# A change to a kernel

A Trainium2 kernel in raw Bass. Each change is traced through the code before it is run; then its result is given, and at the end why.

## The inputs

From the reference program:

~~~python
kernel_name = 'mk_adj_resnorm_d4_adj_r2_ce3f48'
~~~

The reference program's inputs, by name, type and shape:

~~~text
x: float32 [5120, 64]
adj: float32 [5120, 5120]
L0_gnn_W_u: float32 [64, 64]
L0_gnn_diag_u: float32 [2048]
L0_gnn_par_u: float32 [2]
L0_gnn_W_i: float32 [64, 64]
L0_gnn_diag_i: float32 [3072]
L0_gnn_par_i: float32 [2]
L0_gnn_ln_gamma: float32 [64]
L0_gnn_ln_beta: float32 [64]
L2_gnn_W: float32 [128, 64]
L2_gnn_b: float32 [64]
L3_gnn_weight: float32 [4, 64, 64]
L3_gnn_bias: float32 [64]
~~~

## The kernel

This version passes the check below. Parts that the changes do not touch are left out, as marked.

~~~python
from contextlib import ExitStack
import concourse.bass as bass
from concourse import mybir
F32 = mybir.dt.float32
ALU = mybir.AluOpType
ACT = mybir.ActivationFunctionType
AX = mybir.AxisListType
P = 128
LN_EPS = 1e-5
L2_EPS = 1e-12
def build(nc, x, adj, w_u, diag_u, par_u, w_i, diag_i, par_i, gamma, beta, l2_w, l2_b, l3_w, l3_b, out):
    N, F = x.shape
    BLK = 512
    NB = N // BLK
    TB = BLK // P
    NT = N // P
    UB = diag_u.shape[0] // BLK
    UT = UB * TB
    SWEEPS = 6
    HEAD = (0,) + (SWEEPS - 1) * (2,)
    SLOW_ENDS = (1, 2)
    QUICK_ENDS = (3, 4)
    REACH = 12
    HOLD, HELD = (3, 5), 3
    HT = TB // 2
    RING, NAT, NAT_FAR = 12, 6, 2
    SLOTS = 16
    BLOCKS = NB * NB
    COLUMN = NB // 2
    assert NB % 2 == 0 and RING >= NB + 2 and RING + NAT - NAT_FAR == SLOTS
    at_dram = nc.dram_tensor("a_transposed", [NB, NB, P, TB * BLK], F32, kind="Internal").ap()
# ... lines 32 to 35 left out
    with ctx:
        def sb(name, shape, dt=F32):
            return ctx.enter_context(nc.sbuf_tensor(name, shape, dt))
        def pb(name):
            return ctx.enter_context(nc.psum_tensor(name, [P, BLK], F32))
        def sem(name):
            return ctx.enter_context(nc.semaphore(name))
        blk = sb("blk", [P, SLOTS, TB, BLK])
        rows = sb("rows", [P, NT, F])
        part = sb("part", [P, N])
        row_part = sb("row_part", [P, NT, NB])
        inv_deg = sb("inv_deg", [P, NT])
        u_rows = sb("u_rows", [P, TB, F])
        u_turned = sb("u_turned", [P, BLK])
        x_turned = u_turned[0:F, :]
        ta, tb_, tc, centred = (sb(f"temp{k}", [P, TB, F]) for k in range(4))
        stats = sb("stats", [P, TB, nc.vector.BN_STATS_DIM])
        mean_var = sb("mean_var", [P, TB, nc.vector.BN_AGGR_DIM])
        row_sum = sb("row_sum", [P, TB])
        power_in = sb("power_in", [P, TB])
        power_out = sb("power_out", [P, TB])
        ident = sb("ident", [P, P])
        ident2 = sb("ident2", [P, F])
        w0 = sb("w0", [P, 2, F])
        first_copy = sb("first_copy", [P, 1])
        w2x = sb("w2x", [P, 2, F])
        w3x = sb("w3x", [P, 2, F])
        x_close = sb("x_close", [P, TB, F])
        twice = sb("twice", [P, 2, F])
        wide = sb("wide", [P, 2, 2, F])
        diag_flat = sb("diag_flat", [NT, P])
        diag = sb("diag", [P, NT])
        par = sb("par", [P, 2, 2])
        par_prod = sb("par_prod", [P, 2])
        vec = sb("vec", [P, 4, F])
        minus_half = sb("minus_half", [P, TB])
        with nc.sbuf_tensor("nat_far", [P, NAT_FAR, TB, BLK], F32) as nat_far, \
                nc.sbuf_tensor("e", [P, NT, F], F32) as e_rows:
            pass
        vectors = sb("vectors", [P, NT, 2, F])
        base = sb("base", [P, NT, F])
        ps_t = [pb(f"ps_turn{k}") for k in range(TB)]
        ps_u = [pb(f"ps_u{k}") for k in range(2)]
        ps_h = [pb(f"ps_h{k}") for k in range(2)]
        back_halves = [ps[:, :].rearrange("p (t h f) -> p t f h", t=TB, h=2) for ps in ps_u]
        ps_both = ps_u
        ps_own = [ps_h, [ps_u[0], ps_t[2]]]
        yw = [[ps_t[n][:, :].rearrange("p (t k f) -> p t k f", t=TB, k=2)[:, :, k, :] for k in range(2)]
              for n in range(2)]
        yw_wide = [ps_t[n][:, :].rearrange("p (t g) -> p t g", t=TB) for n in range(2)]
        y_halves = [ps_t[n][:, :].rearrange("p (t h f) -> p t f h", t=TB, h=2) for n in range(2)]
        ps_xt = ps_t[3]
        xw = [ps_t[2][:, 0:HT * P].rearrange("p (t f) -> p t f", t=HT),
              ps_t[3][:, HT * P:TB * P].rearrange("p (t f) -> p t f", t=HT)]
        x_in_turned = [u_turned[:, 0:HT * P], part[:, 0:HT * P]]
        xw_even = ps_u[1][:, 0:HT * F].rearrange("p (t f) -> p t f", t=HT)
        xw_odd = [ps[:, HT * P:HT * P + HT * F].rearrange("p (t f) -> p t f", t=HT) for ps in ps_h]
        consts_loaded = sem("consts_loaded")
        par_loaded = sem("par_loaded")
        weights_loaded = sem("weights_loaded")
# ... lines 96 to 110 left out
        u_ready = sem("u_ready")
# ... lines 112 to 114 left out
        multiplied = sem("multiplied")
        h_added = sem("h_added")
        last_h_done = sem("last_h_done")
        hy_ready = sem("hy_ready")
        raw_loaded = [sem(f"raw_loaded{k}") for k in range(SLOTS)]
        block_done = sem("block_done")
# ... lines 121 to 124 left out
        y_back = sem("y_back")
        y_used = sem("y_used")
        var_ready = sem("var_ready")
        pow_ready = sem("pow_ready")
        rows_ready = sem("rows_ready")
        out_ready = sem("out_ready")
        stored = sem("stored")
        block = ctx.enter_context(nc.Block())
        N_CONSTS, N_X_LOADS, N_WEIGHTS = 4, 3, 20
        N_ROOTS = 6 * NB
        BASES = (1, 2)
        def at(s, r):
            return NB - 1 - r if s % 2 == 0 else r
        BOTH, END, BEGIN = range(3)
        blocks = []
        after, mid, ahead = {}, {}, {}
        def then(what, s, r, where=None):
            after.setdefault(len(blocks), []).append((what, s, r))
            if where is not None:
                where.setdefault(len(blocks), []).append((what, s, r))
        for s in range(SWEEPS):
            head = HEAD[s]
# ... lines 147 to 156 left out
            else:
                def diagonal(rows):
                    for r in rows:
                        blocks.append((s, r, r, BEGIN))
                        then("keep", s, r)
# ... lines 162 to 165 left out
                for r in range(head + 1, NB):
                    blocks += [(s, r, q, BOTH) for q in range(r - 1)]
                    if r % 2 == 1 and head + 2 < r < NB - 1:
                        diagonal(late)
                        late = []
                    blocks += [(s, r, r - 1, BOTH)]
                    then("turn", s, r, mid)
                    late.append(r)
                diagonal(late[:-1])
            after_head = HEAD[s + 1]
            blocks += [(s + 1, r, q, END) for r in range(after_head, 1, -1) for q in range(1, r)]
            blocks += [(s, NB - 1, NB - 1, BEGIN)]
            then("keep", s, NB - 1)
            then("turn", s + 1, 0, mid)
            blocks += [(s + 1, r, 0, END) for r in range(after_head, 0, -1)]
            for r in range(1, after_head + 1):
                then("turn", s + 1, r, ahead if s + 1 < SWEEPS - 1 else mid)
        turn_at = {(s, r): b for b, events in after.items() for what, s, r in events if what == "turn"}
        for s in BASES:
            for r in range(NB):
                if r < 4:
                    b = turn_at[s, 4] + 1 + 2 * r
                elif r < NB - 2:
                    b = turn_at[s, r + 1] + 3
                elif r == NB - 2:
                    b = turn_at[s, NB - 1]
                else:
                    b = turn_at[s + 1, 0] - 1
# ... lines 194 to 202 left out
        def opens(b):
            return group[b] not in group[:b]
        def closes(b):
            return group[b] not in group[b + 1:]
        in_both = [(s, r) for s in range(1, SWEEPS - 1) for r in range(HEAD[s] + 1, NB)]
        def n_kept(s, r):
            return sum(k <= (s, r) for k in in_both)
        def nat_slot(n):
            return RING + n % NAT if n % NAT < NAT - NAT_FAR else None
        def nat(n):
            return nat_far[:, n % NAT - (NAT - NAT_FAR)] if nat_slot(n) is None else blk[:, nat_slot(n)]
# ... lines 214 to 216 left out
        for b, (s, r, q, which) in enumerate(blocks):
# ... lines 218 to 245 left out
        def raw(slot):
            return blk[:, slot]
        def half(k):
            return slice(k % 2 * F, (k % 2 + 1) * F)
        def y_parts(s, r):
            return slice(0, P) if s == SWEEPS - 1 or r <= HEAD[s] else half(s - 1)
        @block.sync
        def _(sp):
            for n in range(BLOCKS):
# ... lines 255 to 261 left out
                if n == 0:
                    sp.dma_start(rows[:, 0:4 * TB, :], x_rows[:, 0:4 * TB, :]).then_inc(x_first_loaded, 16)
                    sp.dma_start(par[:, 0, :], par_u.partition_broadcast(P)).then_inc(par_loaded, 16)
                    sp.dma_start(par[:, 1, :], par_i.partition_broadcast(P)).then_inc(par_loaded, 16)
                if n == 1:
                    sp.dma_start(rows[:, 4 * TB:NT, :], x_rows[:, 4 * TB:NT, :]).then_inc(x_loaded, 16)
                    for h in range(2):
                        sp.dma_start(w0[half(h), 1, :], w_i).then_inc(x_loaded, 16)
            n_there = [0] * RING
            def wait_stored(n):
                if n_there[n % RING] < n // RING + 1:
                    n_there[n % RING] = n // RING + 1
                    sp.wait_ge(at_stored[n % RING], 16 * n_there[n % RING])
            for (i, j), slot, b in loads:
# ... lines 276 to 278 left out
                if b >= 0:
                    sp.wait_ge(block_done, b + 1)
                elif slot < RING:
                    sp.wait_ge(multiplied, left_turned[slot] + 1)
# ... lines 283 to 295 left out
        def _(pool):
            nc.gpsimd.memset(ident[:, :], 0.0).then_inc(ident_ready, 1)
            pool.wait_ge(ident_ready, 1)
            nc.gpsimd.affine_select(out=ident[:, :], in_=ident[:, :], compare_op=ALU.not_equal, fill=1.0,
                                    base=0, pattern=[[-1, P]], channel_multiplier=1).then_inc(ident_ready, 1)
            with pool.Fori(0, N_ROOTS) as n:
                pool.wait_ge(var_ready, n + 1)
                nc.gpsimd.tensor_tensor(power_out[:, :], power_in[:, :], minus_half[:, :], ALU.pow)\
                    .then_inc(pow_ready, 1)
        @block.scalar
        def _(act):
            def const(dst, src, loaded=consts_loaded):
                act.dma_start(dst, src).then_inc(loaded, 16)
            const(diag_flat[0:UT, :], diag_u.rearrange("(t p) -> t p", p=P))
            const(diag_flat[UT:NT, :], diag_i.rearrange("(t p) -> t p", p=P))
            for h in range(2):
                const(w0[half(h), 0, :], w_u)
            act.wait_ge(ident_ready, 2)
            nc.scalar.activation(first_copy[:, :], ident[:, 0:1], ACT.Copy)
            def load_rows_of_l0():
                for k, v in enumerate((gamma, beta, l2_b, l3_b)):
                    const(vec[:, k, :], v.partition_broadcast(P), weights_loaded)
            def load_x_weights():
                for h in range(2):
                    const(w2x[half(h), 0, :], l2_w[0:F, :], weights_loaded)
                    const(w2x[half(h), 1, :], l2_w[F:2 * F, :], weights_loaded)
                    const(w3x[half(h), 0, :], l3_w[0], weights_loaded)
                    const(w3x[half(h), 1, :], l3_w[2], weights_loaded)
            def load_turn_weights():
                for h in range(2):
                    const(twice[half(h), 0, :], l2_w[F:2 * F, :], weights_loaded)
                    const(twice[half(h), 1, :], l3_w[3], weights_loaded)
                    for k in range(2):
                        const(wide[half(h), k, 1, :], l3_w[k + 1], weights_loaded)
            def store(n):
                j, i = divmod(n, NB)
                act.wait_ge(at_evacuated, TB * (n + 1))
                act.dma_start(at_dram[i, j], blk[:, n % RING].rearrange("p t n -> p (t n)"))\
                    .then_inc(at_stored[n % RING], 16)
# ... lines 335 to 352 left out
            def keep_own(b, s, r):
                act.wait_ge(block_done, b)
                act.wait_ge(y_back, NB * s + r + 1)
                i = at(s, r)
                parts = half(s - 1) if (s, r) in in_both else slice(0, P)
                nc.scalar.activation(part[parts, i * BLK:(i + 1) * BLK], ps_own[s == 0][r % 2][parts, :],
                                     ACT.Copy).then_inc(own_copied, 1)
# ... lines 360 to 375 left out
        def _(pe):
            pe.wait_ge(ident_ready, 2)
            def turn_diag():
                pe.wait_ge(consts_loaded, 16 * N_CONSTS)
                pe.matmul(ps_u[1][:, 0:NT], diag_flat[:, :], ident[0:NT, 0:NT], start=True, stop=True)\
                    .then_inc(diag_turned, 1)
            def turn_x_in(i):
                pe.wait_ge(x_first_loaded, 16)
                if i > 3:
                    pe.wait_ge(x_loaded, 16 * N_X_LOADS)
                if i > 1:
                    pe.wait_ge(xw_used, i - 1)
                for u in range(HT):
                    mm = pe.transpose(ps_h[i % 2][:, u * P:(u + 1) * P],
                                      rows[:, i * TB + 2 * u:i * TB + 2 * u + 2, :].rearrange("p t f -> p (t f)"),
                                      ident[:, :])
                mm.then_inc(xt_ready, 1)
            def times_w(i):
                pe.wait_ge(xt_copied, i + 1)
                if i > 0:
                    pe.wait_ge(xw_used, i)
                for t in range(TB):
                    xw_t = (xw_even if t % 2 == 0 else xw_odd[i % 2])[:, t // 2, :]
                    mm = pe.matmul(xw_t, x_in_turned[i % 2][half(t), t // 2 * P:(t // 2 + 1) * P],
                                   w0[half(t), int(i >= UB), :], start=True, stop=True)
                mm.then_inc(xw_ready, 1)
            def turn_block(n):
                pe.wait_ge(nat_loaded[n % NAT], 16 * (n // NAT + 1))
                for t in range(TB):
                    if n > 0:
                        pe.wait_ge(at_evacuated, TB * (n - 1) + t + 1)
                    for c in range(TB):
                        mm = pe.transpose(ps_t[t][:, c * P:(c + 1) * P], nat(n)[:, c, t * P:(t + 1) * P],
                                          ident[:, :])
                    mm.then_inc(turned, 1)
            def u_part(n):
                j, i = divmod(n, NB)
                pe.wait_ge(nat_loaded[n % NAT], 16 * (n // NAT + 1))
                if j == 0:
                    pe.wait_ge(e_ready, i + 1)
                elif j > 1 and i == 0:
                    pe.wait_ge(u_ready, j - 1)
                for c in range(TB):
                    mm = pe.matmul(ps_u[j % 2][half(c), :], e_rows[:, i * TB + c, :], nat(n)[:, c, :],
                                   start=i == 0 and c < 2, stop=i == NB - 1 and c >= TB - 2)
                mm.then_inc(u_added, 1)
            def u_turn_back(j):
                pe.wait_ge(u_copied, j + 1)
                for t in range(TB):
                    mm = pe.transpose(ps_u[j % 2][:, t * P:(t + 1) * P], u_turned[:, t * P:(t + 1) * P], ident[:, :])
                mm.then_inc(u_back, 1)
            def h_part(n):
                pe.wait_ge(u_ready, n // NB + 1)
                pe.wait_ge(at_evacuated, TB * (n + 1))
                if n > 1:
                    pe.wait_ge(h_added, n - 1)
                for t in range(TB):
                    mm = pe.matmul(ps_h[n % 2][half(t), :], u_rows[:, t, :], blk[:, n % RING, t, :],
                                   start=t < 2, stop=t >= TB - 2)
                mm.then_inc(multiplied, 1)
            turn_block(0)
            turn_diag()
# ... lines 438 to 453 left out
            for p in range(COLUMN, BLOCKS // 2):
                u_part(2 * p)
                u_part(2 * p + 1)
                if p % COLUMN == 0:
                    u_turn_back(p // COLUMN - 1)
                turn_block(2 * p)
                turn_block(2 * p + 1)
                h_part(2 * p - NB)
                h_part(2 * p + 1 - NB)
            u_turn_back(NB - 1)
            pe.wait_ge(u_ready, NB)
            as_it_is = ident2[:, :]
            TURN = (None, as_it_is, twice[:, 0, :], wide[:, 0].rearrange("p k f -> p (k f)"),
                    wide[:, 1].rearrange("p k f -> p (k f)"), twice[:, 1, :])
            def turn(s, r):
                i, n = at(s, r), NB * s + r
                if r > 0:
                    pe.wait_ge(y_added, (NB - 1) * (s - 1) + r)
                else:
                    pe.wait_ge(own_copied, NB * s)
                    if n_kept(s - 1, NB - 1) > 0:
                        pe.wait_ge(own_added, n_kept(s - 1, NB - 1))
                pe.wait_ge(y_used, n - 1)
                if s == 1:
                    for t in range(TB):
                        mm = pe.transpose(ps_t[n % 2][:, t * P:(t + 1) * P],
                                          part[:, i * BLK + t * P:i * BLK + (t + 1) * P], ident[:, :])
                    mm.then_inc(y_back, 1)
                    return
                dst = yw_wide[n % 2] if s in (3, 4) else yw[n % 2][0]
                for t in range(TB):
                    mm = pe.matmul(dst[:, t, :], part[:, i * BLK + t * P:i * BLK + (t + 1) * P],
                                   TURN[s], start=True, stop=True)
                mm.then_inc(y_back, 1)
            def turn_x(s, r):
                m = NB * (s - BASES[0]) + r
                pe.wait_ge(x_closed, m + 1)
                if m > 0:
                    pe.wait_ge(xt_copied, NB * s + r)
                    pe.wait_ge(xw_used, NB * s + r)
                else:
                    pe.wait_ge(own_copied, NB)
                for u in range(HT):
                    mm = pe.transpose(ps_xt[:, u * P:(u + 1) * P],
                                      x_close[:, 2 * u:2 * u + 2, :].rearrange("p t f -> p (t f)"), ident[:, :])
                mm.then_inc(xt_ready, 1)
            def times_x(s, r):
                pe.wait_ge(xt_copied, NB * s + r + 1)
                weights = w2x[:, :, :].rearrange("p k f -> p (k f)") if s == 1 else w3x[:, 0, :]
                for t in range(TB):
                    mm = pe.matmul(xw[t % 2][:, t // 2, 0:(2 if s == 1 else 1) * F],
                                   u_turned[half(t), t // 2 * P:(t // 2 + 1) * P],
                                   weights[half(t)], start=True, stop=True)
                mm.then_inc(xw_ready, 1)
            DO = {"turn": turn, "turn_x": turn_x, "times_x": times_x}
            def multiply_block(b):
                for what, s, r in ahead.get(b, ()):
                    DO[what](s, r)
                s, r, q, which = blocks[b]
                if load_no[span_of[b]] > 0:
                    pe.wait_ge(raw_loaded[slot_of[span_of[b]]], 16 * load_no[span_of[b]])
                if which != BEGIN:
                    pe.wait_ge(rows_ready, NB * s - q)
                if which != END:
                    pe.wait_ge(rows_ready, NB * s + q + 1)
                start, stop = opens(b), closes(b)
                if start and group[b][0] == "own":
                    if NB * s + r > 1:
                        pe.wait_ge(own_copied, NB * s + r - 1)
                        n_added = n_kept(s, r - 2) if r > 1 else n_kept(s - 1, NB - 2 + r)
                        if n_added > 0:
                            pe.wait_ge(own_added, n_added)
                elif start:
                    ps, pr = (s, r - 2) if r > 2 else (s - 1, NB - (2 if r == 2 else 1))
                    if ps > 0:
                        pe.wait_ge(y_added, (NB - 1) * (ps - 1) + pr)
                        if n_kept(ps, pr) > 0:
                            pe.wait_ge(kept, n_kept(ps, pr))
                    elif r == 2:
                        pe.wait_ge(own_copied, NB - 1)
                bank = ps_own[s == 0][r % 2] if which == BEGIN else ps_both[r % 2]
                tiles = raw(slot_of[span_of[b]])
                for t in range(TB):
                    if t == HT:
                        for what, s_then, r_then in mid.get(b, ()):
                            DO[what](s_then, r_then)
                    vs = vectors[:, at(s, q) * TB + t]
                    first, last = start and t == 0, stop and t == TB - 1
                    if which == BOTH:
                        left, acc = vs.rearrange("p h f -> p (h f)"), bank[:, :]
                    else:
                        k = s - 1 if which == END else s
                        left = vs[:, k % 2, :]
                        acc = bank[half(t), :]
                        first, last = start and t < 2, stop and t >= TB - 2
                    mm = pe.matmul(acc, left, tiles[:, t, :], start=first, stop=last)
                mm.then_inc(block_done, 1)
            def last_h_part(e):
                if e < 2:
                    pe.wait_ge(h_added, BLOCKS - NB + e - 1)
                else:
                    pe.wait_ge(hy_ready, e - 1)
                for t in range(TB):
                    mm = pe.matmul(ps_h[e % 2][half(t), :], u_rows[:, t, :],
                                   blk[:, (BLOCKS - 1 - e) % RING, t, :],
                                   start=t < 2, stop=t >= TB - 2)
                mm.then_inc(last_h_done, 1)
            row_0 = [[b for b in range(len(blocks)) if blocks[b][0] == 0 and blocks[b][1] == r]
                     for r in range(NB - 2)]
            pe.wait_ge(at_evacuated, TB * BLOCKS)
            last_h_part(0)
            for e in range(NB):
                i = NB - 1 - e
                pe.wait_ge(hy_ready, e + 1)
                if e > 1:
                    pe.wait_ge(y_used, e - 1)
                for t in range(TB):
                    mm = pe.transpose(ps_t[e % 2][:, t * P:(t + 1) * P],
                                      part[:, i * BLK + t * P:i * BLK + (t + 1) * P], ident[:, :])
                mm.then_inc(y_back, 1)
                for k in range(1 if e == 0 else e + 2, min(e + 3, NB)):
                    last_h_part(k)
                for b in row_0[e - 1] if 1 <= e <= NB - 2 else ():
                    multiply_block(b)
            for b in range(len(row_0) * (len(row_0) + 1) // 2, len(blocks)):
                multiply_block(b)
            for what, s, r in mid.get(len(blocks), ()):
                DO[what](s, r)
        @block.vector
        def _(dve):
            V = nc.vector
# ... lines 585 to 593 left out
            dve.drain()
            def by_pairs(t):
                return t[:, :, :].rearrange("p (t k) f -> p k t f", k=2)
            def copy_x_in(i):
                dve.wait_ge(xt_ready, i + 1)
                if i > 1:
                    dve.wait_ge(xw_ready, i - 1)
                V.tensor_copy(x_in_turned[i % 2], ps_h[i % 2][:, 0:HT * P]).then_inc(xt_copied, 1)
            def make_e(i):
                tiles = slice(i * TB, (i + 1) * TB)
                dve.wait_ge(xw_ready, i + 1)
                diag_i = diag[:, tiles].rearrange("p (t k) -> p k t", k=2)
                for k in range(2):
                    V.tensor_tensor(by_pairs(ta)[:, k], (xw_even, xw_odd[i % 2])[k],
                                    diag_i[:, k].unsqueeze(2).broadcast_to([P, HT, F]), ALU.mult)
                dve.drain().then_inc(xw_used, 1)
                V.tensor_tensor(e_rows[:, tiles, :], rows[:, tiles, :], ta[:, :, :], ALU.add).then_inc(e_ready, 1)
                dve.drain()
            def add_h(n):
                cols = slice(n % NB * BLK, (n % NB + 1) * BLK)
                dve.wait_ge(multiplied, n + 1)
                if n < NB:
                    V.tensor_copy(part[:, cols], ps_h[n % 2][:, :]).then_inc(h_added, 1)
                else:
                    V.tensor_tensor(part[:, cols], part[:, cols], ps_h[n % 2][:, :], ALU.add)\
                        .then_inc(h_added, 1)
            def copy_u(j):
                dve.wait_ge(u_added, NB * (j + 1))
                V.tensor_copy(u_turned[:, :], ps_u[j % 2][:, :]).then_inc(u_copied, 1)
            def copy_u_rows(j):
                dve.wait_ge(u_back, j + 1)
                V.reduce_sum(u_rows[:, :, :], back_halves[j % 2], AX.X).then_inc(u_ready, 1)
            def sum_rows(n):
                j, i = divmod(n, NB)
                dve.wait_ge(nat_loaded[n % NAT], 16 * (n // NAT + 1))
                V.reduce_sum(row_part[:, i * TB:(i + 1) * TB, j], nat(n), AX.X).then_inc(nat_summed, 1)
            copy_x_in(0)
            copy_x_in(1)
            make_e(0)
            make_e(1)
            for p in range(COLUMN):
                later = [i for i in (2 * p + 2, 2 * p + 3) if i < NB]
                sum_rows(2 * p)
# ... lines 637 to 642 left out
            for p in range(COLUMN, BLOCKS // 2):
                sum_rows(2 * p)
                sum_rows(2 * p + 1)
                if p % COLUMN == 0:
                    copy_u_rows(p // COLUMN - 1)
                if p % COLUMN == COLUMN - 1:
                    copy_u(p // COLUMN)
                add_h(2 * p - NB)
                add_h(2 * p + 1 - NB)
            copy_u_rows(NB - 1)
            roots = [0]
            def ask_root():
                dve.drain().then_inc(var_ready, 1)
                roots[0] += 1
                return roots[0]
            def over_rows(v):
                return v.unsqueeze(2).broadcast_to([P, TB, F])
            def vec_rows(k):
                return vec[:, k, :].unsqueeze(1).broadcast_to([P, TB, F])
            def rows_of(t, i):
                return t[:, i * TB:(i + 1) * TB]
            def vectors_of(k, i):
                return rows_of(vectors, i)[:, :, k % 2, :]
            def moments(src):
                for t in range(TB):
                    V.bn_stats(stats[:, t, :], src[:, t, :])
                dve.drain()
                for t in range(TB):
                    V.bn_aggr(mean_var[:, t, :], stats[:, t, :])
                dve.drain()
            def norm(src, dst, meanwhile=None):
                moments(src)
                V.tensor_scalar(power_in[:, :], mean_var[:, :, 1], LN_EPS, None, ALU.add)
                asked = ask_root()
                V.tensor_tensor(centred[:, :, :], src[:, :, :], over_rows(mean_var[:, :, 0]), ALU.subtract)
                dve.drain()
                if meanwhile is not None:
                    meanwhile()
                dve.wait_ge(pow_ready, asked)
                V.tensor_tensor(dst, centred[:, :, :], over_rows(power_out[:, :]), ALU.mult)
            def times_plus(dst, left, by_row, right):
                for t in range(TB):
                    V.scalar_tensor_tensor(out=dst[:, t, :], in0=left[:, t, :], scalar=by_row[:, t:t + 1],
                                           in1=right[:, t, :], op0=ALU.mult, op1=ALU.add)
            def end_l0(i, n, meanwhile=None, soon=None):
                x_i = rows_of(rows, i)
                dve.wait_ge(y_back, n + 1)
                V.reduce_sum(ta[:, :, :], y_halves[n % 2], AX.X)
                dve.drain().then_inc(y_used, 1)
                moments(ta)
                V.tensor_scalar(power_in[:, :], mean_var[:, :, 1], LN_EPS, None, ALU.add)
                asked = ask_root()
                for t in range(TB):
                    V.scalar_tensor_tensor(out=tb_[:, t, :], in0=ta[:, t, :], scalar=mean_var[:, t, 0:1],
                                           in1=vec[:, 0, :], op0=ALU.subtract, op1=ALU.mult)
                V.scalar_tensor_tensor(out=x_i, in0=x_i, scalar=2.0, in1=vec_rows(1), op0=ALU.mult, op1=ALU.add)
                dve.drain()
                dve.wait_ge(pow_ready, asked)
                times_plus(ta, tb_, power_out, x_i)
                dve.drain()
                norm(ta, vectors_of(0, i), meanwhile)
                dve.drain().then_inc(rows_ready, 1)
            def end_l1(i, n, meanwhile=None, soon=None):
                x_i = vectors_of(0, i)
                V.tensor_scalar(tb_[:, :, :], x_i, 0.9, 1.0, ALU.mult, ALU.add)
                dve.wait_ge(y_back, n + 1)
                V.reduce_sum(tc[:, :, :], y_halves[n % 2], AX.X)
                dve.drain().then_inc(y_used, 1)
                V.scalar_tensor_tensor(out=ta[:, :, :], in0=tc[:, :, :], scalar=0.01, in1=x_i,
                                       op0=ALU.mult, op1=ALU.mult)
# ... lines 713 to 721 left out
            def base_l2(i, n):
                dve.wait_ge(xw_ready, n + 1)
                deg_i = rows_of(inv_deg, i).rearrange("p (t k) -> p k t", k=2)
                for k in range(2):
                    V.tensor_tensor(by_pairs(ta)[:, k], xw[k][:, :, F:2 * F],
                                    deg_i[:, k].unsqueeze(2).broadcast_to([P, HT, F]), ALU.mult)
                    V.tensor_tensor(by_pairs(tb_)[:, k], xw[k][:, :, 0:F],
                                    vec[:, 2, :].unsqueeze(1).broadcast_to([P, HT, F]), ALU.add)
                dve.drain().then_inc(xw_used, 1)
                V.tensor_tensor(rows_of(base, i), ta[:, :, :], tb_[:, :, :], ALU.add)
                dve.drain()
            def end_l2(i, n, meanwhile=None, soon=None):
                x_i = vectors_of(1, i)
                dve.wait_ge(y_back, n + 1)
                times_plus(tb_, yw[n % 2][0], rows_of(inv_deg, i), rows_of(base, i))
                dve.drain().then_inc(y_used, 1)
                V.scalar_tensor_tensor(out=ta[:, :, :], in0=tb_[:, :, :], scalar=0.0, in1=tb_[:, :, :],
                                       op0=ALU.max, op1=ALU.mult)
# ... lines 740 to 750 left out
                dve.wait_ge(pow_ready, asked)
                times_plus(tb_, tc, power_out, x_i)
                dve.drain()
                norm(tb_, vectors_of(2, i))
                dve.drain().then_inc(rows_ready, 1)
            def base_l3(i, n):
                dve.wait_ge(xw_ready, n + 1)
                for k in range(2):
                    V.tensor_tensor(by_pairs(ta)[:, k], xw[k][:, :, 0:F],
                                    vec[:, 3, :].unsqueeze(1).broadcast_to([P, HT, F]), ALU.add)
                dve.drain().then_inc(xw_used, 1)
                V.tensor_tensor(rows_of(base, i), ta[:, :, :], vectors_of(2, i), ALU.add)
                dve.drain()
            def end_t1(i, n, meanwhile=None, soon=None):
                dve.wait_ge(y_back, n + 1)
                V.tensor_copy(vectors_of(3, i), yw[n % 2][0]).then_inc(rows_ready, 1)
                V.tensor_tensor(rows_of(base, i), yw[n % 2][1], rows_of(base, i), ALU.add)
                dve.drain().then_inc(y_used, 1)
            def end_t2(i, n, meanwhile=None, soon=None):
                total = rows_of(base, i)
                dve.wait_ge(y_back, n + 1)
                V.scalar_tensor_tensor(out=vectors_of(4, i), in0=yw[n % 2][0], scalar=2.0, in1=vectors_of(2, i),
                                       op0=ALU.mult, op1=ALU.subtract).then_inc(rows_ready, 1)
                V.scalar_tensor_tensor(out=total, in0=yw[n % 2][1], scalar=2.0, in1=total,
                                       op0=ALU.mult, op1=ALU.add)
                dve.drain().then_inc(y_used, 1)
            def end_l3(i, n, meanwhile=None, soon=None):
                dve.wait_ge(y_back, n + 1)
                V.scalar_tensor_tensor(out=ta[:, :, :], in0=yw[n % 2][0], scalar=2.0, in1=rows_of(base, i),
                                       op0=ALU.mult, op1=ALU.add)
                dve.drain().then_inc(y_used, 1)
                norm(ta, rows_of(rows, i), meanwhile)
                dve.drain().then_inc(out_ready, 1)
            ENDS = (None, end_l1, end_l2, end_t1, end_t2, end_l3)
            def add_last_h(e):
                cols = slice((NB - 1 - e) * BLK, (NB - e) * BLK)
                dve.wait_ge(last_h_done, e + 1)
                V.tensor_tensor(part[:, cols], part[:, cols], ps_h[e % 2][:, :], ALU.add)
                dve.drain().then_inc(hy_ready, 1)
            def add_ahead(e):
                for k in range(1 if e == 0 else e + 2, min(e + 3, NB)):
                    add_last_h(k)
            add_last_h(0)
            dve.wait_ge(weights_loaded, 16 * N_WEIGHTS)
            for e in range(NB):
                end_l0(NB - 1 - e, e, lambda: add_ahead(e))
            V.reduce_sum(inv_deg[:, :], row_part[:, :, :], AX.X)
            V.tensor_tensor(w3x[:, 0, :], w3x[:, 0, :], w3x[:, 1, :], ALU.subtract)
            V.tensor_tensor(wide[:, 0, 1, :], wide[:, 0, 1, :], twice[:, 1, :], ALU.subtract)
            for k in range(2):
                V.tensor_copy(wide[:, k, 0, :], ident2[:, :])
            dve.drain()
            V.tensor_scalar(inv_deg[:, :], inv_deg[:, :], 1.0, 1.0, ALU.add, ALU.max)
            dve.drain()
            V.reciprocal(inv_deg[:, :], inv_deg[:, :])
            dve.drain()
            def add_y(s, r):
                i = at(s, r)
                if r <= HEAD[s]:
                    dve.wait_ge(block_done, turn_at[s, 1])
                else:
                    dve.wait_ge(block_done, turn_at[s, r])
                dve.wait_ge(own_copied, NB * s - r)
                if n_kept(s - 1, NB - 1 - r) > 0:
                    dve.wait_ge(own_added, n_kept(s - 1, NB - 1 - r))
                cols, parts = slice(i * BLK, (i + 1) * BLK), y_parts(s, r)
                V.tensor_tensor(part[parts, cols], part[parts, cols], ps_both[r % 2][parts, :], ALU.add)\
                    .then_inc(y_added, 1)
            keep_at = {(s, r): b for b, events in after.items() for what, s, r in events if what == "keep"}
            def keep_both(s, r):
                cols, parts = slice(at(s, r) * BLK, (at(s, r) + 1) * BLK), half(s)
                dve.wait_ge(y_back, NB * s + r + 1)
                V.tensor_copy(part[parts, cols], ps_both[r % 2][parts, :]).then_inc(kept, 1)
            def add_own(s, r):
                cols, parts = slice(at(s, r) * BLK, (at(s, r) + 1) * BLK), half(s)
                dve.wait_ge(kept, n_kept(s, r))
                dve.wait_ge(block_done, keep_at[s, r])
                V.tensor_tensor(part[parts, cols], part[parts, cols], ps_own[0][r % 2][parts, :], ALU.add)\
                    .then_inc(own_added, 1)
            for b in sorted(after):
                for what, s, r in after[b]:
                    i, n = at(s, r), NB * s + r
                    if what == "keep" and (s, r) in in_both and not (s in SLOW_ENDS and r == NB - 3):
                        add_own(s, r)
                    if what == "base":
                        (base_l2 if s == 1 else base_l3)(i, n)
                    if what == "turn":
                        early = range(1, HEAD[s] + 1)
                        def first_rows():
                            for k in early:
                                add_y(s, k)
                        if r > 0 and r not in early:
                            add_y(s, r)
                        if r == 0 and s in QUICK_ENDS:
                            ENDS[s](i, n)
                            first_rows()
                        elif r == 0 and s == SWEEPS - 1:
                            first_rows()
                            ENDS[s](i, n)
                        elif r == NB - 1 and s in SLOW_ENDS:
                            ENDS[s](i, n, soon=lambda: add_own(s, r - 2))
                        else:
                            ENDS[s](i, n, first_rows if r == 0 else None)
                        if (s, r) in in_both:
                            keep_both(s, r)
_INS = ["x", "adj", "L0_gnn_W_u", "L0_gnn_diag_u", "L0_gnn_par_u", "L0_gnn_W_i", "L0_gnn_diag_i", "L0_gnn_par_i",
        "L0_gnn_ln_gamma", "L0_gnn_ln_beta", "L2_gnn_W", "L2_gnn_b", "L3_gnn_weight", "L3_gnn_bias"]
def kernel(**inputs):
# ... lines 859 to 863 left out
    for name in _INS:
        a = np.ascontiguousarray(inputs[name])
        arrays[f"in_{name}"] = a
        args.append(nc.dram_tensor(f"in_{name}", a.shape, mybir.dt.from_np(a.dtype), kind="ExternalInput").ap())
    out = nc.dram_tensor("out_0", arrays["in_x"].shape, F32, kind="ExternalOutput").ap()
# ... lines 869 to 872 left out
~~~

## The check

Each version is built for the chip and then run in the instruction-level simulator with its race detector on. The run must end, and the outputs must be finite and agree with the reference within bounds. A version can fail by a data race, a semaphore race, a deadlock, NaN or inf, wrong values, a read of memory that it has not written, or a refusal by the build. The simulator fills memory that was never written with NaN and refuses most reads of bytes that still belong to an earlier tile.

## Change 1, to the kernel above

~~~diff
--- before.py
+++ after.py
@@ -59,8 +59,9 @@
         w0 = sb("w0", [P, 2, F])
         first_copy = sb("first_copy", [P, 1])
         w2x = sb("w2x", [P, 2, F])
-        w3x = sb("w3x", [P, 2, F])
+        w3x = sb("w3x", [P, 3, F])
         x_close = sb("x_close", [P, TB, F])
+        u_last = x_close
         twice = sb("twice", [P, 2, F])
         wide = sb("wide", [P, 2, 2, F])
         diag_flat = sb("diag_flat", [NT, P])
@@ -79,6 +80,7 @@
         ps_h = [pb(f"ps_h{k}") for k in range(2)]
         back_halves = [ps[:, :].rearrange("p (t h f) -> p t f h", t=TB, h=2) for ps in ps_u]
         ps_both = ps_u
+        ps_last_h = ps_h + [ps_u[1], ps_t[3]]
         ps_own = [ps_h, [ps_u[0], ps_t[2]]]
         yw = [[ps_t[n][:, :].rearrange("p (t k f) -> p t k f", t=TB, k=2)[:, :, k, :] for k in range(2)]
               for n in range(2)]
@@ -130,7 +132,7 @@
         out_ready = sem("out_ready")
         stored = sem("stored")
         block = ctx.enter_context(nc.Block())
-        N_CONSTS, N_X_LOADS, N_WEIGHTS = 4, 3, 20
+        N_CONSTS, N_X_LOADS, N_WEIGHTS = 4, 3, 22
         N_ROOTS = 6 * NB
         BASES = (1, 2)
         def at(s, r):
@@ -173,11 +175,13 @@
                     late.append(r)
                 diagonal(late[:-1])
             after_head = HEAD[s + 1]
-            blocks += [(s + 1, r, q, END) for r in range(after_head, 1, -1) for q in range(1, r)]
+            second = [(s + 1, r, q, END) for r in range(after_head, 1, -1) for q in range(1, r)]
+            blocks += [] if s in (0,) else second
             blocks += [(s, NB - 1, NB - 1, BEGIN)]
             then("keep", s, NB - 1)
             then("turn", s + 1, 0, mid)
-            blocks += [(s + 1, r, 0, END) for r in range(after_head, 0, -1)]
+            blocks += [(s + 1, r, 0, END) for r in range(1, after_head + 1)]
+            blocks += second if s in (0,) else []
             for r in range(1, after_head + 1):
                 then("turn", s + 1, r, ahead if s + 1 < SWEEPS - 1 else mid)
         turn_at = {(s, r): b for b, events in after.items() for what, s, r in events if what == "turn"}
@@ -320,7 +324,8 @@
                     const(w2x[half(h), 0, :], l2_w[0:F, :], weights_loaded)
                     const(w2x[half(h), 1, :], l2_w[F:2 * F, :], weights_loaded)
                     const(w3x[half(h), 0, :], l3_w[0], weights_loaded)
-                    const(w3x[half(h), 1, :], l3_w[2], weights_loaded)
+                    const(w3x[half(h), 1, :], l3_w[3], weights_loaded)
+                    const(w3x[half(h), 2, :], l3_w[2], weights_loaded)
             def load_turn_weights():
                 for h in range(2):
                     const(twice[half(h), 0, :], l2_w[F:2 * F, :], weights_loaded)
@@ -458,13 +463,14 @@
                     u_turn_back(p // COLUMN - 1)
                 turn_block(2 * p)
                 turn_block(2 * p + 1)
+                if p == BLOCKS // 2 - 1:
+                    u_turn_back(NB - 1)
                 h_part(2 * p - NB)
                 h_part(2 * p + 1 - NB)
-            u_turn_back(NB - 1)
             pe.wait_ge(u_ready, NB)
             as_it_is = ident2[:, :]
             TURN = (None, as_it_is, twice[:, 0, :], wide[:, 0].rearrange("p k f -> p (k f)"),
-                    wide[:, 1].rearrange("p k f -> p (k f)"), twice[:, 1, :])
+                    wide[:, 1].rearrange("p k f -> p (k f)"), None)
             def turn(s, r):
                 i, n = at(s, r), NB * s + r
                 if r > 0:
@@ -474,7 +480,7 @@
                     if n_kept(s - 1, NB - 1) > 0:
                         pe.wait_ge(own_added, n_kept(s - 1, NB - 1))
                 pe.wait_ge(y_used, n - 1)
-                if s == 1:
+                if s in (1, SWEEPS - 1):
                     for t in range(TB):
                         mm = pe.transpose(ps_t[n % 2][:, t * P:(t + 1) * P],
                                           part[:, i * BLK + t * P:i * BLK + (t + 1) * P], ident[:, :])
@@ -499,9 +505,9 @@
                 mm.then_inc(xt_ready, 1)
             def times_x(s, r):
                 pe.wait_ge(xt_copied, NB * s + r + 1)
-                weights = w2x[:, :, :].rearrange("p k f -> p (k f)") if s == 1 else w3x[:, 0, :]
-                for t in range(TB):
-                    mm = pe.matmul(xw[t % 2][:, t // 2, 0:(2 if s == 1 else 1) * F],
+                weights = (w2x if s == 1 else w3x)[:, 0:2, :].rearrange("p k f -> p (k f)")
+                for t in range(TB):
+                    mm = pe.matmul(xw[t % 2][:, t // 2, :],
                                    u_turned[half(t), t // 2 * P:(t // 2 + 1) * P],
                                    weights[half(t)], start=True, stop=True)
                 mm.then_inc(xw_ready, 1)
@@ -551,10 +557,10 @@
             def last_h_part(e):
                 if e < 2:
                     pe.wait_ge(h_added, BLOCKS - NB + e - 1)
-                else:
-                    pe.wait_ge(hy_ready, e - 1)
-                for t in range(TB):
-                    mm = pe.matmul(ps_h[e % 2][half(t), :], u_rows[:, t, :],
+                elif e >= len(ps_last_h):
+                    pe.wait_ge(hy_ready, e - len(ps_last_h) + 1)
+                for t in range(TB):
+                    mm = pe.matmul(ps_last_h[e % len(ps_last_h)][half(t), :], u_last[:, t, :],
                                    blk[:, (BLOCKS - 1 - e) % RING, t, :],
                                    start=t < 2, stop=t >= TB - 2)
                 mm.then_inc(last_h_done, 1)
@@ -571,7 +577,7 @@
                     mm = pe.transpose(ps_t[e % 2][:, t * P:(t + 1) * P],
                                       part[:, i * BLK + t * P:i * BLK + (t + 1) * P], ident[:, :])
                 mm.then_inc(y_back, 1)
-                for k in range(1 if e == 0 else e + 2, min(e + 3, NB)):
+                for k in range(1 if e == 0 else e + 4, min(e + 5, NB)):
                     last_h_part(k)
                 for b in row_0[e - 1] if 1 <= e <= NB - 2 else ():
                     multiply_block(b)
@@ -622,11 +628,17 @@
                 V.tensor_copy(u_turned[:, :], ps_u[j % 2][:, :]).then_inc(u_copied, 1)
             def copy_u_rows(j):
                 dve.wait_ge(u_back, j + 1)
-                V.reduce_sum(u_rows[:, :, :], back_halves[j % 2], AX.X).then_inc(u_ready, 1)
+                V.reduce_sum((u_rows if j < NB - 1 else u_last)[:, :, :], back_halves[j % 2], AX.X).then_inc(u_ready, 1)
             def sum_rows(n):
                 j, i = divmod(n, NB)
                 dve.wait_ge(nat_loaded[n % NAT], 16 * (n // NAT + 1))
                 V.reduce_sum(row_part[:, i * TB:(i + 1) * TB, j], nat(n), AX.X).then_inc(nat_summed, 1)
+            def double_x(i):
+                dve.wait_ge(weights_loaded, 16 * N_WEIGHTS)
+                x_i = rows[:, i * TB:(i + 1) * TB, :]
+                V.scalar_tensor_tensor(out=x_i, in0=x_i, scalar=2.0,
+                                       in1=vec[:, 1, :].unsqueeze(1).broadcast_to([P, TB, F]),
+                                       op0=ALU.mult, op1=ALU.add)
             copy_x_in(0)
             copy_x_in(1)
             make_e(0)
@@ -647,9 +659,13 @@
                     copy_u_rows(p // COLUMN - 1)
                 if p % COLUMN == COLUMN - 1:
                     copy_u(p // COLUMN)
+                if p == BLOCKS // 2 - 1:
+                    copy_u_rows(NB - 1)
                 add_h(2 * p - NB)
                 add_h(2 * p + 1 - NB)
-            copy_u_rows(NB - 1)
+                if 0 <= p - 3 * COLUMN < NB:
+                    double_x(p - 3 * COLUMN)
+            dve.drain()
             roots = [0]
             def ask_root():
                 dve.drain().then_inc(var_ready, 1)
@@ -695,7 +711,6 @@
                 for t in range(TB):
                     V.scalar_tensor_tensor(out=tb_[:, t, :], in0=ta[:, t, :], scalar=mean_var[:, t, 0:1],
                                            in1=vec[:, 0, :], op0=ALU.subtract, op1=ALU.mult)
-                V.scalar_tensor_tensor(out=x_i, in0=x_i, scalar=2.0, in1=vec_rows(1), op0=ALU.mult, op1=ALU.add)
                 dve.drain()
                 dve.wait_ge(pow_ready, asked)
                 times_plus(ta, tb_, power_out, x_i)
@@ -758,6 +773,7 @@
                 for k in range(2):
                     V.tensor_tensor(by_pairs(ta)[:, k], xw[k][:, :, 0:F],
                                     vec[:, 3, :].unsqueeze(1).broadcast_to([P, HT, F]), ALU.add)
+                    V.tensor_copy(by_pairs(rows_of(rows, i))[:, k], xw[k][:, :, F:2 * F])
                 dve.drain().then_inc(xw_used, 1)
                 V.tensor_tensor(rows_of(base, i), ta[:, :, :], vectors_of(2, i), ALU.add)
                 dve.drain()
@@ -769,45 +785,48 @@
             def end_t2(i, n, meanwhile=None, soon=None):
                 total = rows_of(base, i)
                 dve.wait_ge(y_back, n + 1)
-                V.scalar_tensor_tensor(out=vectors_of(4, i), in0=yw[n % 2][0], scalar=2.0, in1=vectors_of(2, i),
+                V.scalar_tensor_tensor(out=vectors_of(4, i), in0=yw[n % 2][0], scalar=2.0, in1=rows_of(rows, i),
                                        op0=ALU.mult, op1=ALU.subtract).then_inc(rows_ready, 1)
                 V.scalar_tensor_tensor(out=total, in0=yw[n % 2][1], scalar=2.0, in1=total,
                                        op0=ALU.mult, op1=ALU.add)
                 dve.drain().then_inc(y_used, 1)
             def end_l3(i, n, meanwhile=None, soon=None):
                 dve.wait_ge(y_back, n + 1)
-                V.scalar_tensor_tensor(out=ta[:, :, :], in0=yw[n % 2][0], scalar=2.0, in1=rows_of(base, i),
+                V.reduce_sum(tc[:, :, :], y_halves[n % 2], AX.X)
+                dve.drain().then_inc(y_used, 1)
+                V.scalar_tensor_tensor(out=ta[:, :, :], in0=tc[:, :, :], scalar=2.0, in1=rows_of(base, i),
                                        op0=ALU.mult, op1=ALU.add)
-                dve.drain().then_inc(y_used, 1)
+                dve.drain()
                 norm(ta, rows_of(rows, i), meanwhile)
                 dve.drain().then_inc(out_ready, 1)
             ENDS = (None, end_l1, end_l2, end_t1, end_t2, end_l3)
             def add_last_h(e):
                 cols = slice((NB - 1 - e) * BLK, (NB - e) * BLK)
                 dve.wait_ge(last_h_done, e + 1)
-                V.tensor_tensor(part[:, cols], part[:, cols], ps_h[e % 2][:, :], ALU.add)
+                V.tensor_tensor(part[:, cols], part[:, cols], ps_last_h[e % len(ps_last_h)][:, :], ALU.add)
                 dve.drain().then_inc(hy_ready, 1)
             def add_ahead(e):
                 for k in range(1 if e == 0 else e + 2, min(e + 3, NB)):
                     add_last_h(k)
             add_last_h(0)
-            dve.wait_ge(weights_loaded, 16 * N_WEIGHTS)
             for e in range(NB):
                 end_l0(NB - 1 - e, e, lambda: add_ahead(e))
             V.reduce_sum(inv_deg[:, :], row_part[:, :, :], AX.X)
-            V.tensor_tensor(w3x[:, 0, :], w3x[:, 0, :], w3x[:, 1, :], ALU.subtract)
+            V.tensor_tensor(w3x[:, 0, :], w3x[:, 0, :], w3x[:, 2, :], ALU.subtract)
             V.tensor_tensor(wide[:, 0, 1, :], wide[:, 0, 1, :], twice[:, 1, :], ALU.subtract)
-            for k in range(2):
-                V.tensor_copy(wide[:, k, 0, :], ident2[:, :])
+            V.tensor_copy(wide[:, 0, 0, :], ident2[:, :])
+            V.tensor_copy(wide[:, 1, 0, :], twice[:, 1, :])
             dve.drain()
             V.tensor_scalar(inv_deg[:, :], inv_deg[:, :], 1.0, 1.0, ALU.add, ALU.max)
             dve.drain()
             V.reciprocal(inv_deg[:, :], inv_deg[:, :])
             dve.drain()
+            head_at = {(s, r): b + 1 for b, (s, r, q, which) in enumerate(blocks)
+                       if which == END and r <= HEAD[s] and closes(b)}
             def add_y(s, r):
                 i = at(s, r)
                 if r <= HEAD[s]:
-                    dve.wait_ge(block_done, turn_at[s, 1])
+                    dve.wait_ge(block_done, head_at[s, r])
                 else:
                     dve.wait_ge(block_done, turn_at[s, r])
                 dve.wait_ge(own_copied, NB * s - r)
@@ -827,6 +846,7 @@
                 dve.wait_ge(block_done, keep_at[s, r])
                 V.tensor_tensor(part[parts, cols], part[parts, cols], ps_own[0][r % 2][parts, :], ALU.add)\
                     .then_inc(own_added, 1)
+            done_early = [(SWEEPS - 1, 3), (SWEEPS - 1, 4)]
             for b in sorted(after):
                 for what, s, r in after[b]:
                     i, n = at(s, r), NB * s + r
@@ -839,7 +859,7 @@
                         def first_rows():
                             for k in early:
                                 add_y(s, k)
-                        if r > 0 and r not in early:
+                        if r > 0 and r not in early and (s, r) not in done_early:
                             add_y(s, r)
                         if r == 0 and s in QUICK_ENDS:
                             ENDS[s](i, n)
@@ -849,6 +869,11 @@
                             ENDS[s](i, n)
                         elif r == NB - 1 and s in SLOW_ENDS:
                             ENDS[s](i, n, soon=lambda: add_own(s, r - 2))
+                        elif s == SWEEPS - 1 and r == 2:
+                            add_y(s, 3)
+                            ENDS[s](i, n)
+                        elif s == SWEEPS - 1 and r == 3:
+                            ENDS[s](i, n, lambda: add_y(SWEEPS - 1, 4))
                         else:
                             ENDS[s](i, n, first_rows if r == 0 else None)
                         if (s, r) in in_both:
~~~

### Trace

1. The diff in order.
- `w3x` grows to [P,3,F]; `u_last` aliases `x_close`.
- `ps_last_h` is a list of four banks: `ps_h[0]`, `ps_h[1]`, `ps_u[1]`, `ps_t[3]`.
- `N_WEIGHTS` goes from 20 to 22.
- The tail blocks of each sweep are reordered: row 1 closes before row 2, and for s=0 `second` moves last.
- w3x gets l3_w[3] in column 1 and l3_w[2] in column 2.
- `u_turn_back(NB-1)` and `copy_u_rows(NB-1)` move into the last trip.
- TURN[5] is None; sweep 5 transposes instead.
- `times_x` is 2F wide for both sweeps.
- `last_h_part`/`add_last_h` rotate over four banks; PE runs up to four parts ahead.
- `double_x` replaces the in-place doubling of end_l0, and the weight wait moves with it.
- base_l3 writes `rows`; end_t2 reads it; end_l3 reduces halves; `wide[:,1,0]` changes.
- `head_at` replaces turn_at[s,1]; `add_y(5,3)` and `add_y(5,4)` run early.

2. Sizes. `SLOTS`=16, RING=12 and NB+2≤12 allow NB=8: blk is 131072 bytes, rows 8192, part 16384, vectors 16384, base 8192. NB=8 is taken below; it also makes nat_far plus e equal to vectors plus base. Growth is 256 bytes in a total near 196000, so there is room.

3. Weight count. load_rows_of_l0 gives 4, load_x_weights 2*5=10, load_turn_weights 2*(2+2)=8. The sum is 22, and 352 is the full count.

4. Early `u_turn_back(7)`. At p=31 PE does u_part(62),(63), turn_block(62),(63), then waits `u_copied` 8. DVE does sum_rows(62),(63), copy_u(7) because 31%4=3, then waits `u_back` 8. Neither waits on the other's later work. Does copy_u_rows(7) overwrite rows that h_part(54),(55) still read? Those read `u_rows` of column 6, while column 7 goes to `u_last`. The read in last_h_part comes after `pe.wait_ge(u_ready, NB)`. The suspicion closes there.

5. x_close's other writer is the ScalarE copy that signals `x_closed`, left out; it comes after the first end_l1. The first end_l1 follows end_l0(7), and add_last_h(7) in add_ahead(5) has waited `last_h_done` 8. All reads of `u_last` are finished.

6. Four banks, by hand. Part 0 waits h_added 55 and part 1 waits 56. At e=0 PE issues 1,2,3,4; at e=1 part 5; e=2 part 6; e=3 part 7; e=4 gives range(8,8). All eight appear once. Part 2 writes ps_u[1]: its last reader copy_u_rows(7) is covered by u_ready 8. Part 3 writes ps_t[3]: `at_evacuated` TB*BLOCKS precedes. Part 4 waits hy_ready 1, part 5 waits 2, part 6 waits 3, part 7 waits 4, each the DVE read of the same bank four parts before.

7. Do the interleaved sweep-0 blocks meet ps_u[1] or ps_t[3]? Six rows hold 6*7/2=21 blocks, diagonal included, of kind BEGIN on `ps_own[True]`=[ps_u[0], ps_t[2]]. The transposes use ps_t[0], ps_t[1]. The banks are separate. DVE's add_ahead(0) needs parts 1,2, add_ahead(1) needs 3; PE is already ahead, so no cycle.

8. `double_x` runs at p=12..19, i=0..7. Readers of `rows` before it are turn_x_in(i) and make_e(i), both finished in the first phase through xt_ready and the drain at the end of make_e. `vec[:,1]` is beta, so rows=2x+beta as before, and end_l0 reads it after many drains. gamma is covered by the same wait.

9. Can the wait at p=12 stall for ever? It needs ACT to issue all 22 loads. With DVE held after add_h(17), PE can still reach turn_block(29) before h_part(20) asks for h_added 19, so ACT can evacuate up to 29. Where ACT calls the three load functions is left out; no printed line puts them beyond that point. This stays a residual risk.

10. The added `dve.drain()` orders add_h(55) ahead of add_last_h(0), which reads the same part columns.

11. Reorder, s=0: the tail is now (0,7,7,BEGIN), (1,1,0), (1,2,0), (1,2,1). Block (1,1,0) waits rows_ready 8, hence after add_last_h(6) freed ps_u[1]. Block (1,2,0) opens row 2 and waits own_copied 7, which is the copy of (0,6) out of ps_u[0]. turn(1,0) in mid waits own_copied 8, satisfied by ACT after (0,7,7). For s≥1, (s+1,2,1) still opens row 2; (s+1,1,0) waits y_added and kept of (s,7), DVE work not depending on that block.

12. `head_at` records the closing END block of rows 1 and 2. add_y(s,1) reads ps_u[1] while PE writes ps_u[0] for row 2: a different bank. Row 3 reopens ps_u[1] only after y_added of (s,1). y_added still rises in row order.

13. Early adds in sweep 5. At event (5,2) DVE waits for row 3's blocks. PE first issues turn(5,1) and turn(5,2): `y_used` n-1 is 41 for n=42, given by end (5,0). Row 3 opens on y_added of (5,1), done. END blocks need rows_ready ≤ 40. turn(5,3) waits y_used 42, given by end (5,1), already run. In end (5,3), add_y(5,4) waits row 4, whose opening needs y_added (5,2); turn(5,3) has its y_added from the early call. No cycle. The own_added waits concern sweep 4 and are already met.

14. Algebra. Let x be the L3 input, y1=Lx, y2=2Ly1-x. base_l3 stores x(W0-W2)+b+x in base and xW3 in rows, because w3x columns 0:2 are W0-W2 and W3. end_t1 adds y1(W1-W3). end_t2's yw[0] is (Ly1)W3 through `wide[:,1,0]`=twice[:,1], so vectors_of(4)=2(Ly1)W3-xW3=y2W3; yw[1] adds 2(Ly1)W2. end_l3 adds 2L(y2W3). The sum is the previous polynomial, with W3 moved ahead of L.

15. Was the half sum kept? Previously K=128 with W3 in both halves added the halves; now `y_halves` and reduce_sum add them after a 128x128 transpose. The transpose fills all 512 columns of ps_t[n%2], every column read. Two separate ends use y_used before reuse, and `tc` is drained before its read.

16. times_x writes [P,2F]=128 columns per t into xw, whose last dimension is P=128. ps_t[2] columns 0:256 and ps_t[3] columns 256:512 do not touch ps_xt columns 0:256. The copy into `rows` has one PSUM input, legal for VectorE by the Trainium skill's PSUM page. It precedes `drain().then_inc(xw_used, 1)`, so the bank is not rewritten under it. rows is next read in end_t2, then overwritten by end_l3 for the same i.

17. No printed line gives a fault. The riskiest new access is the run-ahead into ps_u[1] and ps_t[3]; `pe.wait_ge(hy_ready, e - len(ps_last_h) + 1)` with u_ready 8 and at_evacuated closes it. The open matter is the unseen place of the weight loads against the wait at p=12. The forecast is a pass.

Verdict before the run: it passes the check (chance of passing: 80 in 100).

### Result

The version passed the check. It also gave the right result on a Trainium2 chip.

## Why change 1 passed

A near version failed with a data race:

~~~text
RaceCondition: Single-core race (core 0)
READ(part) without proper synchronization with prior op WRITE(part) which is DVE instruction #265, but this READ is only synchronized with DVE instructions through #264.
Prior Instruction I-9415 : DVE TensorTensor wait:S[multiplied]>=90 out=[dt.float32@part_set+4608:[[5120, 128], [1, 512]]] in=[dt.float32@part_set+4608:[[5120, 128], [1, 512]], dt.float32@ps_h1_set:[[512, 128], [1, 512]]] op=AluOpType.add  update:S[h_added]++1
[cut]
~~~

From that version to this one:

~~~diff
--- before.py
+++ after.py
@@ -666,4 +666,5 @@
                 if 0 <= p - 3 * COLUMN < NB:
                     double_x(p - 3 * COLUMN)
+            dve.drain()
             roots = [0]
             def ask_root():
~~~

The message's row of 5120 elements makes NB 10, and `part_set+4608` is column block 9. The write waits `multiplied` 90, so it is `add_h(89)`, the last one. The read is likely `add_last_h(0)`, whose `cols` begin at 9*512 = 4608.

Its wait does not cover that write. `last_h_done` 1 comes from `last_h_part(0)`, which waited `h_added` at `BLOCKS - NB + e - 1` = 89. The 89th increment is `add_h(88)`. That fits "only synchronized with DVE instructions through #264", with `add_h(89)` as #265.

In the earlier kernel `copy_u_rows(NB - 1)` followed the last `add_h`. Its `u_ready` increment passed through `pe.wait_ge(u_ready, NB)` into `last_h_done`, so #265 was covered. This change moves that call in front of `add_h(88)`, and `u_ready` 10 then says nothing about `add_h(89)`. The added `dve.drain()` after the loop restores the order, and it is the only line that differs from the near version.

The rule comes from the message and from the Trainium skill's VectorE page, where the implicit flush between two DVE operations is not a data fence. Its PSUM page says that a drain instruction waits for the engine to go idle. Whether the near version reads stale data on the chip is not run.

The trace in hindsight. The forecast was right. Step 10 decided it, but "add_h(55)" is `add_h(89)`, and it did not show why `h_added` falls one short.

Wrong numbers follow from step 2, "NB=8": it is 10.
- Step 2 itself: `rows` and `base` are 10240 bytes each, `part` and `vectors` 20480 each, and the total is near 208500, not 196000. `nat_far` plus `e` is 26624 bytes against 30720 for `vectors` plus `base`, so the equality that was taken as support for 8 does not hold.
- Step 4, "p=31": 49.
- Step 5, "add_last_h(7) in add_ahead(5)": 9 in 7.
- Step 6, "waits h_added 55": 89; "All eight": ten parts.
- Step 7, "6*7/2=21": 8*9/2 = 36.
- Step 8, "p=12..19": 15..24.
- Step 9, "after add_h(17)": 21.
- Step 11, "rows_ready 8": 10.
- Step 13, "41 for n=42": 51 for 52.

Step 17's "riskiest new access" missed the read of `part`. Steps 5 and 9 rested on left-out lines; the pass settles the stall of step 9 in the simulator.

To carry over. When a call that signals a semaphore moves ahead of the last writes to a buffer, recount which write the next reader's remaining waits reach, same-engine reads included, and look for a drain that covers any write left over.
